# A change to a kernel

A Trainium2 kernel in raw Bass. Each change is traced through the code before it is run; then its result is given, and at the end why.

## The inputs

The reference program's inputs, by name, type and shape:

~~~text
L0_attn_hidden_states: float32 [4, 1024, 128]
L0_attn_Wq: float32 [128, 128]
L0_attn_bq: float32 [128]
L0_attn_Wk: float32 [8, 128]
L0_attn_Wv: float32 [8, 128]
L0_attn_bv: float32 [8]
L0_attn_Wo: float32 [128, 128]
L0_attn_bo: float32 [128]
L0_ffn_w_gate: int32 [384, 128]
L0_ffn_w_up: int32 [384, 128]
L0_ffn_w_down: int32 [128, 384]
L1_attn_Wq: float32 [128, 128]
L1_attn_bq: float32 [128]
L1_attn_Wk: float32 [128, 128]
L1_attn_bk: float32 [128]
L1_attn_Wv: float32 [128, 128]
L1_attn_bv: float32 [128]
L1_attn_Wo: float32 [128, 128]
L1_attn_bo: float32 [128]
L1_attn_beta: float32 [1]
L1_ffn_w_gate: int32 [384, 128]
L1_ffn_w_up: int32 [384, 128]
L1_ffn_w_down: int32 [128, 384]
~~~

## The kernel

This version passes the check below. Parts that the changes do not touch are left out, as marked.

~~~python
import numpy as np
import concourse.bass as bass
from concourse import mybir
from contextlib import ExitStack
F32 = mybir.dt.float32
BF16 = mybir.dt.bfloat16
I32 = mybir.dt.int32
ACT = mybir.ActivationFunctionType
ALU = mybir.AluOpType
AX = mybir.AxisListType
ds = bass.ds
B, T, D = 4, 1024, 128
P = 128
H0, HD = 16, 8
HID, BLK = 384, 3
NT = B * T // P
TPC = 4
CH = TPC * P
NC = B * T // CH
EPS = 1e-5
W_SCALE = float(np.float32(1.0 / 127.0))
Q_SCALE = HD ** -0.5
HG = 2
HPG = H0 // HG
KK = HPG // 2
PAIRS = B * HG
UNITS = 2 * PAIRS
KT = T // P
GROUPS = KT * 2
A_STEPS = TPC * KK * 2
AHEAD = 8
Q_BLOCKS = (0, 1, 2, 0, 1, 0, 1)
K_BLOCKS = (0, 0, 0, 1, 1, 2, 2)
NB = len(Q_BLOCKS)
ROWS = NB * HD
MROWS = 3
W_Q0, W_O0, W_Q1, W_K1, W_V1, W_O1, W_KV0 = range(7)
W_GATE, W_UP, W_DOWN = (7, 16), (10, 19), (13, 22)
NW = 25
def build(nc, x_in, Wq0, bq0, Wk0, Wv0, bv0, Wo0, bo0, wg0, wu0, wd0,
          Wq1, bq1, Wk1, bk1, Wv1, bv1, Wo1, bo1, beta1, wg1, wu1, wd1, out):
    ctx = ExitStack()
    with ctx:
        def sb(name, shape, dt=F32):
            return ctx.enter_context(nc.sbuf_tensor(name, shape, dt))
        def sem(name):
            return ctx.enter_context(nc.semaphore(name))
        q_scr = nc.dram_tensor("q_scr", [3 * HD, PAIRS, KK, 2, T], BF16, kind="Internal").ap()
        k_scr = nc.dram_tensor("k_scr", [NB, B, HG, 32, T], BF16, kind="Internal").ap()
        c_scr = nc.dram_tensor("c_scr", [PAIRS, 2, P, CH], F32, kind="Internal").ap()
        r_scr = nc.dram_tensor("r_scr", [PAIRS, 2, 4, 2, CH], F32, kind="Internal").ap()
        k_rd = k_scr.rearrange("n b g r t -> n (b g) r t")
        xres = sb("xres", [P, NT, D])
        xnT = sb("xnT", [P, B * T])
        wT = sb("wT", [P, NW, D])
        ident = sb("ident", [P, P])
        ones = sb("ones", [P, CH])
        ones_row = sb("ones_row", [MROWS, T], BF16)
        bo_b = sb("bo_b", [P, 2, D])
        cols = sb("cols", [P, 24])
        bq0c, kvbc, bq1c, bk1c, bv1c = (cols[:, n:n + 1] for n in range(5))
        bq1s, bk1s, be = (cols[:, n:n + 1] for n in range(5, 8))
        q_bias, k_bias = cols[:, 8:9], cols[:, 9:10]
        nq_bias, nk_bias, nbe = (cols[:, n:n + 1] for n in range(10, 13))
        dq_b, dk_b = cols[:, 13:14], cols[:, 14:15]
        stats = sb("stats", [P, NT, 6])
        mv = sb("mv", [P, NT, 2])
        rstd = sb("rstd", [P, NT])
        vare = sb("vare", [P, NT])
        tmp32 = sb("tmp32", [P, NT])
        probs = sb("probs", [P, 2, 4, CH])
        xn = probs[:, :, :, :].rearrange("p a b n -> p (a b n)").rearrange("p (n d) -> p n d", d=D)
        v_all = sb("v_all", [P, PAIRS, KT, 2, 32])
        v_st = sb("v_st", [P, 2, KT, 2, 32])
        qa = sb("qa", [P, 2, KK, CH], BF16)
        ka = sb("ka", [P, 2, T], BF16)
        qb = sb("qb", [P, 2, KK, CH], BF16)
        kb = sb("kb", [P, 2, T], BF16)
        mx = sb("mx", [P, 2, 2, KK, TPC, 2])
        negmax = sb("negmax", [P, 2, 2 * KK * TPC])
        nm_rest = sb("nm_rest", [32, P])
        nm_rest2 = sb("nm_rest2", [32, P])
        nm_parts = sb("nm_parts", [32, 2, 3, P], BF16)
        ctx_raw = sb("ctx_raw", [P, 2, CH])
        arena = sb("arena", [P, 44 * 512])
        used = [0]
        def part(words):
            used[0] += words
            assert used[0] <= 44 * 512
            return arena[:, used[0] - words:used[0]]
        w_nat = part(NW * D).rearrange("p (n d) -> p n d", d=D)
        w_int = part(18 * D).bitcast(I32).rearrange("p (n d) -> p n d", d=D)
        kvT = part(T)
        k_rest = part(T)
        k_rest2 = part(T)
        k_parts = part(3 * T // 2).bitcast(BF16).rearrange("p (n t) -> p n t", n=3)
        qf = part(2 * CH).rearrange("p (s t) -> p s t", s=2)
        q_rest = part(2 * CH).rearrange("p (s t) -> p s t", s=2)
        q_rest2 = part(2 * CH).rearrange("p (s t) -> p s t", s=2)
        q_parts = part(3 * CH).bitcast(BF16).rearrange("p (s n t) -> p s n t", s=2, n=3)
        used[0] = 0
        def pair_of(n=1):
            return part(2 * n * CH).rearrange("p (s n t) -> p s n t", s=2, n=n)
        hT = pair_of(BLK)
        act_g = pair_of()
        ctx_in, rec_b, ctxn = pair_of(), pair_of(), pair_of()
# ... lines 107 to 111 left out
        ps = ctx.enter_context(nc.psum_tensor("ps", [P, 8, CH], F32))
        ident_ready = sem("ident_ready")
        consts_ready = sem("consts_ready")
        x_loaded = [sem(f"x_loaded{n}") for n in range(NC)]
        w_loaded = sem("w_loaded")
        wi_loaded = sem("wi_loaded")
        small_loaded = sem("small_loaded")
        kb_ones = sem("kb_ones")
        wz_ready = sem("wz_ready")
        w_cast = sem("w_cast")
        w_turned = sem("w_turned")
        w_ready = sem("w_ready")
        wdiff_ready = sem("wdiff_ready")
        x_biased = sem("x_biased")
# ... lines 126 to 147 left out
        be_exp = sem("be_exp")
        a_in = [sem(f"a_in{n}") for n in range(2)]
        b_in = [sem(f"b_in{n}") for n in range(2)]
        m_in = [sem(f"m_in{n}") for n in range(2)]
        a_scores = sem("a_scores")
        max_taken = sem("max_taken")
        negmax_ready = sem("negmax_ready")
        negmax_turned = sem("negmax_turned")
        nm_step = sem("nm_step")
        b_scores = sem("b_scores")
        exp_done = sem("exp_done")
        pv_done = sem("pv_done")
        ctx_taken = sem("ctx_taken")
# ... lines 161 to 182 left out
        def wait(eng, s, count):
            if not isinstance(count, int) or count > 0:
                eng.wait_ge(s, count)
        def address(eng, *aps):
            for ap in aps:
                if not isinstance(ap.offset, int):
                    eng.compute_val(ap.offset * mybir.dt.size(ap.dtype))
        def pairs(eng, body, first, last):
            for i in range(first):
                body(i)
            with eng.Fori(first, PAIRS - last) as i:
                body(i)
            for i in range(PAIRS - last, PAIRS):
                body(i)
        def batches(eng, body):
            body(0)
            with eng.Fori(1, B) as b:
                body(b)
        @block.sync
        def _(sp):
            for c in range(NC):
                sp.dma_start(xres[:, c * TPC:(c + 1) * TPC, :],
                             x_in.rearrange("b t d -> (b t) d")[c * CH:(c + 1) * CH, :]
                             .rearrange("(n p) d -> p n d", p=P)).then_inc(x_loaded[c], 16)
            sp.wait_ge(k_done, 1)
            for n in range(NB):
                for g in range(HG):
                    sp.dma_start(k_scr[n, :, g, :, :], k_parts[:, K_BLOCKS[n], :]).then_inc(k_stored, 16)
            for c in range(NC):
                b, tc = divmod(c, 2)
                sp.wait_ge(q_low, c + 1)
                for p in range(3):
                    dst = bass.AP(tensor=q_scr.tensor,
                                  offset=p * HD * PAIRS * KK * 2 * T + b * HG * KK * 2 * T + tc * CH,
                                  ap=[[T, H0], [PAIRS * KK * 2 * T, HD], [1, CH]])
                    sp.dma_start(dst, q_parts[:, c % 2, p, :]).then_inc(q_stored[c % 2], 16)
            sp.wait_ge(k_stored, 16 * NB * HG)
            sp.wait_ge(v_all_ready, 8)
            sp.wait_ge(v_ones, 3)
            sp.wait_ge(q_stored[0], 48 * NC // 2)
            sp.wait_ge(q_stored[1], 48 * NC // 2)
            def stacks(q_dst, k_dst, i, par):
                moves = []
                for j in range(2):
                    at = 0
                    for n in (3, 2, 2):
                        moves.append((q_dst[64 * j + at * HD:64 * j + (at + n) * HD, par, :, :],
                                      q_scr[0:n * HD, ds(i, 1), :, j, par * CH:(par + 1) * CH].squeeze(1)))
                        at += n
                    moves.append((k_dst[64 * j:64 * j + ROWS, par, :], k_rd[:, ds(i, 1), 0:HD, :].squeeze(1)))
                address(sp, *(src for _, src in moves))
                return moves
            def load_a(i, par):
                u = 2 * i + par
                moves = stacks(qa, ka, i, par)
                wait(sp, a_scores, A_STEPS * (u - 1))
                for dst, src in moves:
                    sp.dma_start(dst, src).then_inc(a_in[par], 16)
            def load_b(i, par):
                u = 2 * i + par
                moves = stacks(qb, kb, i, par)
                moves.append((v_st[:, par, :, :, :].rearrange("p k s c -> p (k s c)"),
                              v_all[:, ds(i, 1), :, :, :].rearrange("p i k s c -> p (i k s c)")))
                wait(sp, pv_done, GROUPS * (u - 1))
                for dst, src in moves:
                    sp.dma_start(dst, src).then_inc(b_in[par], 16)
            def load_m(i, par):
                u = 2 * i + par
                sp.wait_ge(nm_step, 4 * u + 4)
                for j in range(2):
                    for p in range(3):
                        sp.dma_start(qb[64 * j + ROWS + p:64 * j + ROWS + p + 1, par, :, :],
                                     nm_parts[16 * j:16 * j + 16, par, p, :]).then_inc(m_in[par], 16)
            for i in (0, 1):
                load_a(0, i)
            load_b(0, 0)
            load_a(1, 0)
            load_m(0, 0)
            def during(i):
                load_b(i, 1)
                if not isinstance(i, int) or i + 1 < PAIRS:
                    load_a(i + 1, 1)
                load_m(i, 1)
                if not isinstance(i, int) or i + 1 < PAIRS:
                    load_b(i + 1, 0)
                    if not isinstance(i, int) or i + 2 < PAIRS:
                        load_a(i + 2, 0)
                    load_m(i + 1, 0)
            pairs(sp, during, 1, 2)
            for n in range(2):
                sp.wait_ge(ctx_stored[n], 16 * PAIRS)
            src = bass.AP(tensor=c_scr.tensor, offset=16 * CH,
                          ap=[[32 * CH, 4 * UNITS], [CH, 2], [1, CH]])
            sp.dma_start(sums, src).then_inc(sums_in, 16)
            sp.wait_ge(rsum_ready, 1)
# ... lines 278 to 280 left out
            def load_ctx(b):
                for tc in range(2):
                    moves = []
                    for hg in range(HG):
                        for s in range(2):
                            row = 64 * hg + 32 * s
                            moves.append((ctx_in[row:row + 32, tc, 0, :],
                                          c_rd[ds(2 * b + hg, 1), tc, :, 8 * s:8 * s + 8, :].squeeze(0)))
                            moves.append((rec_b[row:row + 32, tc, 0, :],
                                          r_scr[ds(2 * b + hg, 1), tc, :, s, :].squeeze(0).unsqueeze(1)
                                          .broadcast_to([4, HD, CH])))
                    address(sp, *(src for _, src in moves))
                    wait(sp, ctxn_ready, 2 * b + tc - 1)
                    for dst, src in moves:
                        sp.dma_start(dst, src).then_inc(ctx_loaded[tc], 16)
            batches(sp, load_ctx)
            def store(b):
                for tc in range(2):
                    dst = out[ds(b, 1), tc * CH:(tc + 1) * CH, :].squeeze(0).rearrange("(n p) d -> p n d", p=P)
                    address(sp, dst)
                    sp.wait_ge(x_added[1], 2 * b + tc + 1)
                    sp.dma_start(dst, result[:, tc, :, :]).then_inc(out_stored[tc], 16)
            with sp.Fori(0, B) as b:
                store(b)
            for tc in range(2):
                sp.wait_ge(out_stored[tc], 16 * B)
        @block.gpsimd
        def _(pool):
            nc.gpsimd.memset(ident[:, :], 0.0).then_inc(ident_ready, 1)
            nc.gpsimd.memset(ones[:, :], 1.0).then_inc(consts_ready, 1)
            nc.gpsimd.memset(ones_row[:, :], 1.0).then_inc(consts_ready, 1)
            nc.gpsimd.memset(v_all[:, :, :, :, :], 0.0).then_inc(v_ones, 1)
            pool.wait_ge(ident_ready, 1)
            nc.gpsimd.affine_select(out=ident[:, :], in_=ident[:, :], compare_op=ALU.not_equal, fill=1.0,
                                    base=0, pattern=[[-1, P]], channel_multiplier=1).then_inc(ident_ready, 1)
            pool.wait_ge(v_ones, 1)
            for s in range(2):
                nc.gpsimd.memset(v_all[:, :, :, s, 16 + s:17 + s], 1.0).then_inc(v_ones, 1)
            pool.wait_ge(small_loaded, 16 * 15)
            pool.wait_ge(xn_ready[0], NT)
            for t in range(NT):
                nc.gpsimd.tensor_tensor(xres[:, t, :], xres[:, t, :], bo_b[:, 0, :],
                                        ALU.add).then_inc(x_biased, 1)
            def normalise(b):
                for tc in range(2):
                    pool.wait_ge(ctx_loaded[tc], 128 * b + 128)
                    wait(pool, y_done[0], 2 * b + tc - 1)
                    nc.gpsimd.tensor_tensor(ctxn[:, tc, 0, :], ctx_in[:, tc, 0, :], rec_b[:, tc, 0, :],
                                            ALU.mult).then_inc(ctxn_ready, 1)
            batches(pool, normalise)
            pool.wait_ge(xn_ready[1], NT)
            for t in range(NT):
                nc.gpsimd.tensor_tensor(xres[:, t, :], xres[:, t, :], bo_b[:, 1, :],
                                        ALU.add).then_inc(x_biased, 1)
            def combine(b):
# ... lines 336 to 350 left out
        def _(act):
            act.wait_ge(wz_ready, 1)
            for s, w in ((W_Q0, Wq0), (W_O0, Wo0), (W_Q1, Wq1), (W_K1, Wk1), (W_V1, Wv1), (W_O1, Wo1)):
                act.dma_start(w_nat[:, s, :], w).then_inc(w_loaded, 16)
            act.dma_start(w_nat[0:HD, W_KV0, :], Wk0).then_inc(w_loaded, 16)
            act.dma_start(w_nat[HD:2 * HD, W_KV0, :], Wv0).then_inc(w_loaded, 16)
            for n, (g, u, d) in enumerate(((wg0, wu0, wd0), (wg1, wu1, wd1))):
                at = 9 * n
                act.dma_start(w_int[:, at:at + 3, :], g.rearrange("(n p) d -> p n d", p=P)).then_inc(wi_loaded, 16)
                act.dma_start(w_int[:, at + 3:at + 6, :], u.rearrange("(n p) d -> p n d", p=P)).then_inc(wi_loaded, 16)
                act.dma_start(w_int[:, at + 6:at + 9, :], d.rearrange("p (n d) -> p n d", d=D)).then_inc(wi_loaded, 16)
            def col(v):
                return v.rearrange("(d a) -> d a", a=1)
            act.dma_start(bq0c, col(bq0)).then_inc(small_loaded, 16)
            for b in range(B):
                act.dma_start(cols[32 * b + HD:32 * b + 2 * HD, 1:2], col(bv0)).then_inc(small_loaded, 16)
            act.dma_start(bq1c, col(bq1)).then_inc(small_loaded, 16)
            act.dma_start(bk1c, col(bk1)).then_inc(small_loaded, 16)
            act.dma_start(bv1c, col(bv1)).then_inc(small_loaded, 16)
            for n, v in ((5, bq1), (6, bk1)):
                for j in range(2):
                    with nc.allow_non_contiguous_dma(reason="64 single elements"):
                        act.dma_start(cols[j:P:2, n:n + 1], col(v)[1 - j:P:2, :]).then_inc(small_loaded, 16)
            act.dma_start(be, beta1.partition_broadcast(P)).then_inc(small_loaded, 16)
            act.dma_start(bo_b[:, 0, :], bo0.partition_broadcast(P)).then_inc(small_loaded, 16)
            act.dma_start(bo_b[:, 1, :], bo1.partition_broadcast(P)).then_inc(small_loaded, 16)
            for par in range(2):
                for j in range(2):
                    if par == 0 and j == 0:
                        act.wait_ge(consts_ready, 2)
                    act.dma_start(kb[64 * j + ROWS:64 * j + ROWS + MROWS, par, :],
                                  ones_row[:, :]).then_inc(kb_ones, 16)
            def std(layer):
                act.wait_ge(stats_step[layer], 2 * NT + 1)
                nc.scalar.activation(rstd[:, :], vare[:, :], ACT.Sqrt).then_inc(std_ready[layer], 1)
            def take_xnT(layer):
                for c in range(NC):
                    act.wait_ge(x_turned[layer], c + 1)
                    nc.scalar.copy(xnT[:, c * CH:(c + 1) * CH], ps[:, 2 + c % 2, :]).then_inc(xnT_ready[layer], 1)
# ... lines 390 to 409 left out
            def take_ctx(i, par):
                u = 2 * i + par
                act.wait_ge(pv_done, GROUPS * (u + 1))
                wait(act, ctx_stored[par], 16 * i)
                nc.scalar.copy(ctx_raw[:, par, :], ps[:, 6 + par, :]).then_inc(ctx_taken, 1)
                act.wait_ge(ctx_taken, u + 1)
                act.dma_start(c_scr[ds(i, 1), par, :, :].squeeze(0), ctx_raw[:, par, :]).then_inc(ctx_stored[par], 16)
            def exps(i):
                for g in range(2 * GROUPS):
                    n = 2 * GROUPS * i + g
                    if g == 1 and not (isinstance(i, int) and i == 0):
                        take_ctx(i - 1, 1)
                    if g == GROUPS + 1:
                        take_ctx(i, 0)
                    wait(act, pv_done, n - 1)
                    for k in range(4):
                        act.wait_ge(b_scores, 4 * n + k + 1)
                        nc.scalar.activation(probs[:, g % 2, k, :], ps[:, 4 + k % 2, :],
                                             ACT.Exp).then_inc(exp_done, 1)
            pairs(act, exps, 1, 0)
            take_ctx(PAIRS - 1, 1)
            def silu(layer, tc, b):
                for k in range(BLK):
                    n = BLK * (2 * b + tc) + k
                    act.wait_ge(gate_done[layer], n + 1)
                    wait(act, h_ready[layer], n - 1)
                    s = (BLK * tc + k) % 2
                    nc.scalar.activation(act_g[:, s, 0, :], ps[:, (0, 3)[layer] + 2 * s, :],
                                         ACT.Silu).then_inc(silu_ready[layer], 1)
            def mix0(b):
                for tc in range(2):
                    silu(0, tc, b)
# ... lines 442 to 444 left out
            def mix1(b):
                for tc in range(2):
                    c = 2 * b + tc
                    act.wait_ge(qk1_done, 2 * c + 1)
                    wait(act, pool_step, 6 * (c - 1) if not isinstance(c, int) or c > 1 else 0)
                    nc.scalar.activation(s_q[:, tc, 0, :], ps[:, 0, :], ACT.Sigmoid, bias=q_bias,
                                         scale=be).then_inc(sig_ready, 1)
# ... lines 452 to 462 left out
        def _(dve):
            nc.vector.memset(w_nat[:, W_KV0, :], 0.0)
            nc.vector.memset(cols[:, :], 0.0).then_inc(wz_ready, 1)
            def layer_norm(layer):
                s = stats_step[layer]
                if layer == 0:
                    for t in range(NT):
                        if t % TPC == 0:
                            dve.wait_ge(x_loaded[t // TPC], 16)
                        nc.vector.bn_stats(stats[:, t, :], xres[:, t, :]).then_inc(s, 1)
                dve.wait_ge(s, NT)
# ... lines 474 to 492 left out
            dve.wait_ge(wi_loaded, 16 * 6)
            nc.vector.tensor_scalar(w_nat[:, 7:NW, :], w_int[:, :, :], W_SCALE, None, ALU.mult).then_inc(w_cast, 1)
            layer_norm(0)
            for n, s in enumerate((W_Q1, W_K1)):
                dve.wait_ge(w_ready, 1)
                v = wT[:, s, :].rearrange("p (h e) -> p h e", e=2)
                t = mx[:, n, :, :, :, :].rearrange("p j k t h -> p (j k t h)")
                nc.vector.tensor_tensor(t, v[:, :, 0], v[:, :, 1], ALU.subtract).then_inc(wdiff_ready, 1)
                dve.wait_ge(wdiff_ready, 3 * n + 1)
                nc.vector.tensor_copy(v[:, :, 0], t).then_inc(wdiff_ready, 1)
                nc.vector.tensor_scalar(v[:, :, 1], t, -1.0, None, ALU.mult).then_inc(wdiff_ready, 1)
            dve.wait_ge(be_exp, 1)
            nc.vector.tensor_tensor(dq_b, bq1c, bq1s, ALU.subtract).then_inc(be_step, 1)
# ... lines 506 to 525 left out
            for h in range(2):
                dve.wait_ge(v_turned, h + 1)
                src = ps[:, 6 + h, :].rearrange("p (k b c) -> p b k c", b=B, c=32)[:, :, :, HD:2 * HD]
                for s in range(2):
                    for g in range(HG):
                        nc.vector.tensor_copy(v_all[:, g:PAIRS:HG, 4 * h:4 * h + 4, s, HD * s:HD * s + HD],
                                              src).then_inc(v_all_ready, 1)
            for c in range(NC):
# ... lines 534 to 542 left out
                nc.vector.tensor_tensor(q_rest2[:, s, :], q_rest[:, s, :], q_parts[:, s, 1, :],
                                        ALU.subtract).then_inc(q_r2, 1)
                dve.wait_ge(q_r2, c + 1)
                nc.vector.tensor_copy(q_parts[:, s, 2, :], q_rest2[:, s, :]).then_inc(q_low, 1)
            def max_step(a, pos):
                par, s = divmod(pos, A_STEPS)
                tt, kk, half = s // (2 * KK), s // 2 % KK, s % 2
                dve.wait_ge(a_scores, a + 1)
                slot = 2 * (pos % 2)
                if s == 0:
                    wait(dve, negmax_ready, a // A_STEPS - 1 if isinstance(a, int) else 0)
                nc.vector.tensor_reduce(mx[:, par, :, kk, tt, half], ps[:, slot:slot + 2, :], AX.X,
                                        ALU.max).then_inc(max_taken, 1)
            def negate_max(a, par, u):
                dve.wait_ge(max_taken, a + 1)
                wait(dve, negmax_turned, u - 1)
                nc.vector.tensor_reduce(negmax[:, par, :],
                                        mx[:, par, :, :, :, :].rearrange("p j k t h -> p (j k t) h"),
                                        AX.X, ALU.max, negate=True).then_inc(negmax_ready, 1)
            def split_max(i, par):
                u = 2 * i + par
                src = ps[0:32, 6 + par, 0:P]
                dve.wait_ge(negmax_turned, u + 1)
                wait(dve, m_in[par], 96 * i)
                nc.vector.tensor_copy(nm_parts[:, par, 0, :], src).then_inc(nm_step, 1)
                dve.wait_ge(nm_step, 4 * u + 1)
                nc.vector.tensor_tensor(nm_rest[:, :], src, nm_parts[:, par, 0, :],
                                        ALU.subtract).then_inc(nm_step, 1)
                dve.wait_ge(nm_step, 4 * u + 2)
                nc.vector.tensor_copy(nm_parts[:, par, 1, :], nm_rest[:, :]).then_inc(nm_step, 1)
                dve.wait_ge(nm_step, 4 * u + 3)
                nc.vector.tensor_tensor(nm_parts[:, par, 2, :], nm_rest[:, :], nm_parts[:, par, 1, :],
                                        ALU.subtract).then_inc(nm_step, 1)
            START = A_STEPS + AHEAD
            for a in range(START):
                max_step(a, a)
                if a == A_STEPS - 1:
                    negate_max(a, 0, 0)
                if a == A_STEPS + 3:
                    split_max(0, 0)
            def maxima(i):
                for g in range(2 * GROUPS):
                    for r in range(2):
                        x = START + 2 * g + r
                        a = 2 * A_STEPS * i + x
                        if isinstance(a, int) and a >= UNITS * A_STEPS:
                            continue
                        max_step(a, x % (2 * A_STEPS))
                        if x % A_STEPS == A_STEPS - 1:
                            n = x // A_STEPS
                            negate_max(a, n % 2, 2 * i + n)
                    if g == 13:
                        split_max(i, 1)
                    if g == 29 and not (isinstance(i, int) and i + 1 >= PAIRS):
                        split_max(i + 1, 0)
            pairs(dve, maxima, 1, 1)
            dve.wait_ge(sums_in, 16)
            nc.vector.reciprocal(rsum, sums).then_inc(rsum_ready, 1)
            def hidden(layer, tc, b):
                wait(dve, y_done[layer], 2 * b + tc - 1)
                for k in range(BLK):
                    n = BLK * (2 * b + tc) + k
                    s = (BLK * tc + k) % 2
                    dve.wait_ge(up_done[layer], n + 1)
                    dve.wait_ge(silu_ready[layer], n + 1)
                    nc.vector.tensor_tensor(hT[:, tc, k, :], act_g[:, s, 0, :],
                                            ps[:, (1, 4)[layer] + 2 * s, :], ALU.mult).then_inc(h_ready[layer], 1)
            def add_y(layer, tc, b):
                c = 2 * b + tc
                dve.wait_ge(y_done[layer], c + 1)
                tiles = xres[:, ds(8 * b + 4 * tc, TPC), :]
                y = ps[:, (4 + tc, 7)[layer], :].rearrange("p (n d) -> p n d", d=D)
                if layer == 1:
# ... lines 616 to 625 left out
            def mix0(b):
                hidden(0, 0, b)
                if not (isinstance(b, int) and b == 0):
                    add_y(0, 1, b - 1)
                hidden(0, 1, b)
                add_y(0, 0, b)
# ... lines 632 to 635 left out
            def linear_attention(b, tc):
# ... lines 637 to 643 left out
                dve.wait_ge(kv_ready, 2 * c + 2)
                wait(dve, pool_step, 6 * (c - 1) if not isinstance(c, int) or c > 1 else 0)
                wait(dve, scans, 4 * c)
                for dst, k in ((c_kv, kv), (c_kvn, kvn), (c_k, s_k), (c_kn, s_kn)):
# ... lines 648 to 650 left out
            def divide(b, tc):
                c = 2 * b + tc
                dve.wait_ge(pool_step, 6 * c + 5)
                nc.vector.reciprocal(p4[:, tc, 0, :], p3[:, tc, 0, :]).then_inc(rden_ready, 1)
                dve.wait_ge(pool_step, 6 * c + 6)
                dve.wait_ge(rden_ready, c + 1)
                wait(dve, y_done[1], c - 1)
                nc.vector.tensor_tensor(attn[:, tc, 0, :], p1[:, tc, 0, :], p4[:, tc, 0, :],
                                        ALU.mult).then_inc(attn_ready, 1)
            def mix1(b):
                for tc in range(2):
                    linear_attention(b, tc)
                    hidden(1, tc, b)
                    divide(b, tc)
                    if tc == 1:
                        add_y(1, 0, b)
                    elif not (isinstance(b, int) and b == 0):
                        add_y(1, 1, b - 1)
# ... lines 669 to 671 left out
        def _(pe):
            def turn(dst, src):
                return nc.tensor.transpose(dst, src, ident[:, :])
            pe.wait_ge(ident_ready, 2)
            pe.wait_ge(w_loaded, 16 * 8)
            pe.wait_ge(wz_ready, 1)
            for g in range((NW + 3) // 4):
# ... lines 679 to 681 left out
                for n in range(4 * g, min(4 * g + 4, NW)):
                    last = turn(ps[:, g % 2, (n % 4) * D:(n % 4 + 1) * D], w_nat[:, n, :])
                last.then_inc(w_turned, 1)
            def turn_xn(layer):
                for c in range(NC):
                    pe.wait_ge(xn_ready[layer], TPC * (c + 1))
                    wait(pe, xnT_ready[layer], c - 1)
                    for n in range(TPC):
                        last = turn(ps[:, 2 + c % 2, n * P:(n + 1) * P], xn[:, TPC * c + n, :])
                    last.then_inc(x_turned[layer], 1)
            turn_xn(0)
            pe.wait_ge(w_ready, (NW + 3) // 4)
            pe.wait_ge(xnT_ready[0], NC)
            for h in range(2):
                for b in range(B):
                    last = nc.tensor.matmul(ps[32 * b:32 * b + 32, 6 + h, :], wT[:, W_KV0, 0:32],
                                            xnT[:, b * T + h * CH:b * T + (h + 1) * CH], start=True, stop=True)
                last.then_inc(kv_proj, 1)
            def project_q(c):
                wait(pe, q_f32, c - 1)
                nc.tensor.matmul(ps[:, 4 + c % 2, :], wT[:, W_Q0, :], xnT[:, c * CH:(c + 1) * CH],
                                 start=True, stop=True).then_inc(q_proj, 1)
            for c in range(2):
                project_q(c)
            pe.wait_ge(kvT_ready, 2)
            for h in range(2):
                for n in range(4):
                    k = 4 * h + n
                    last = turn(ps[:, 6 + h, n * P:(n + 1) * P], kvT[:, k * P:(k + 1) * P])
                last.then_inc(v_turned, 1)
            for c in range(2, NC):
                project_q(c)
            pe.wait_ge(kb_ones, 64)
            pe.wait_ge(q_f32, NC)
            def a_step(a, pos, loads):
                par, s = divmod(pos, A_STEPS)
                tt, kk, half = s // (2 * KK), s // 2 % KK, s % 2
                if s == 0:
                    pe.wait_ge(a_in[par], 128 * (loads + 1))
                wait(pe, max_taken, a - 1)
                for j in range(2):
                    rows = slice(64 * j, 64 * j + ROWS)
                    last = nc.tensor.matmul(ps[:, 2 * (pos % 2) + j, :],
                                            qa[rows, par, kk, tt * P:(tt + 1) * P],
                                            ka[rows, par, half * CH:(half + 1) * CH], start=True, stop=True)
                last.then_inc(a_scores, 1)
            def turn_max(i, par):
                u = 2 * i + par
                pe.wait_ge(negmax_ready, u + 1)
                wait(pe, ctx_taken, u - 1)
                turn(ps[0:32, 6 + par, 0:P], negmax[:, par, :]).then_inc(negmax_turned, 1)
            def b_pair(i, g, k2):
                n = 2 * GROUPS * i + g
                par, u_g = divmod(g, GROUPS)
                kt, slot = divmod(u_g, 2)
                if u_g == 0 and k2 == 0:
                    pe.wait_ge(b_in[par], 144 * (i + 1))
                    pe.wait_ge(m_in[par], 96 * (i + 1))
                for j in range(2):
                    wait(pe, exp_done, 4 * n + 2 * k2 + j - 1)
                    rows = slice(64 * j, 64 * j + ROWS + MROWS)
                    nc.tensor.matmul(ps[:, 4 + j, :], kb[rows, par, kt * P:(kt + 1) * P],
                                     qb[rows, par, 2 * slot + k2, :], start=True, stop=True
                                     ).then_inc(b_scores, 1)
            def pv(i, g):
                n = 2 * GROUPS * i + g
                par, u_g = divmod(g, GROUPS)
                kt, slot = divmod(u_g, 2)
                pe.wait_ge(exp_done, 4 * n + 4)
                if u_g == 0:
                    pe.wait_ge(nm_step, 4 * (2 * i + par) + 4)
                for q in range(4):
                    last = nc.tensor.matmul(ps[32 * q:32 * q + 32, 6 + par, :], v_st[:, par, kt, slot, :],
                                            probs[:, g % 2, q, :], start=(u_g == 0), stop=(u_g == GROUPS - 1))
                last.then_inc(pv_done, 1)
            for a in range(START_A):
                a_step(a, a, 0)
                if a == A_STEPS + 2:
                    turn_max(0, 0)
            def main(i):
                for g in range(2 * GROUPS):
                    b_pair(i, g, 0)
                    if g > 0:
                        pv(i, g - 1)
                    elif not (isinstance(i, int) and i == 0):
                        pv(i - 1, 2 * GROUPS - 1)
                    b_pair(i, g, 1)
                    if g == 13:
                        turn_max(i, 1)
                    if g == 29 and not (isinstance(i, int) and i + 1 >= PAIRS):
                        turn_max(i + 1, 0)
                    for r in range(2):
                        x = START_A + 2 * g + r
                        a = 2 * A_STEPS * i + x
                        if isinstance(a, int) and a >= UNITS * A_STEPS:
                            continue
                        a_step(a, x % (2 * A_STEPS), i + 1)
            pairs(pe, main, 1, 1)
            pv(PAIRS - 1, 2 * GROUPS - 1)
            def gate_up(layer, tc, b):
                rhs = xnT[:, ds(T * b + CH * tc, CH)]
                for k in range(BLK):
                    n = BLK * (2 * b + tc) + k
                    s = (BLK * tc + k) % 2
                    g_bank, u_bank = ((0, 1), (3, 4))[layer]
                    wait(pe, silu_ready[layer], n - 1)
                    nc.tensor.matmul(ps[:, g_bank + 2 * s, :], wT[:, W_GATE[layer] + k, :], rhs,
                                     start=True, stop=True).then_inc(gate_done[layer], 1)
                    wait(pe, h_ready[layer], n - 1)
                    nc.tensor.matmul(ps[:, u_bank + 2 * s, :], wT[:, W_UP[layer] + k, :], rhs,
                                     start=True, stop=True).then_inc(up_done[layer], 1)
            def project(layer, tc, b, mixed, w_out, mixed_ready):
                c = 2 * b + tc
# ... lines 795 to 798 left out
                for n in range(TPC):
# ... lines 800 to 803 left out
                    last = nc.tensor.matmul(dst, mixed[:, tc, 0, n * P:(n + 1) * P], wT[:, w_out, :],
                                            start=False, stop=True)
                last.then_inc(y_done[layer], 1)
            pe.wait_ge(ctx_taken, UNITS)
            def mix0(b):
                gate_up(0, 0, b)
                if not (isinstance(b, int) and b == 0):
                    project(0, 1, b - 1, ctxn, W_O0, ctxn_ready)
                gate_up(0, 1, b)
                project(0, 0, b, ctxn, W_O0, ctxn_ready)
# ... lines 814 to 818 left out
            def qkv(b, tc):
                c = 2 * b + tc
                rhs = xnT[:, ds(T * b + CH * tc, CH)]
                wait(pe, sig_ready, 4 * c - 2 if not isinstance(c, int) or c else 0)
                nc.tensor.matmul(ps[:, 0, :], wT[:, W_Q1, :], rhs, start=True, stop=True).then_inc(qk1_done, 1)
                wait(pe, sig_ready, 4 * c)
                nc.tensor.matmul(ps[:, 1, :], wT[:, W_K1, :], rhs, start=True, stop=True).then_inc(qk1_done, 1)
                wait(pe, kv_ready, 2 * c)
                nc.tensor.matmul(ps[:, 2, :], wT[:, W_V1, :], rhs, start=True, stop=True).then_inc(v1_done, 1)
            def mix1(b):
                for tc in range(2):
                    qkv(b, tc)
                    gate_up(1, tc, b)
                    if tc == 1:
                        project(1, 0, b, attn, W_O1, attn_ready)
                    elif not (isinstance(b, int) and b == 0):
                        project(1, 1, b - 1, attn, W_O1, attn_ready)
            batches(pe, mix1)
            project(1, 1, B - 1, attn, W_O1, attn_ready)
START_A = A_STEPS + AHEAD
_INS = ['L0_attn_hidden_states', 'L0_attn_Wq', 'L0_attn_bq', 'L0_attn_Wk', 'L0_attn_Wv', 'L0_attn_bv',
# ... lines 840 to 842 left out
def kernel(**inputs):
# ... lines 844 to 849 left out
    for name in _INS:
        a = _np.ascontiguousarray(inputs[name])
        arrays[f"in_{name}_dram"] = a
        args.append(nc.dram_tensor(f"in_{name}_dram", a.shape, _mybir.dt.from_np(a.dtype), kind="ExternalInput").ap())
    args.append(nc.dram_tensor("out_0_dram", (B, T, D), F32, kind="ExternalOutput").ap())
# ... lines 855 to 858 left out
~~~

## The check

Each version is built for the chip and then run in the instruction-level simulator with its race detector on. The run must end, and the outputs must be finite and agree with the reference within bounds. A version can fail by a data race, a semaphore race, a deadlock, NaN or inf, wrong values, a read of memory that it has not written, or a refusal by the build. The simulator fills memory that was never written with NaN and refuses most reads of bytes that still belong to an earlier tile. The race detector takes semaphore waits and drains, with what follows from them, as order. Queue order serves between TensorE's matmuls and transposes, except in the row-tile case below; on another engine it does not order a compute instruction's write after an earlier compute instruction's read, whatever the distance. It also counts as data races, when nothing orders them, two engines on one PSUM bank and 32-partition quadrant, reads included; two matmuls from different row tiles of one tiling mode into one bank and quadrant; and two Pool instructions in which different Q7 cores both read or both write the same 16 partitions, the cores being counted from each operand's start partition. A wait on an engine's compute instruction covers its earlier compute instructions. Most reads of SBUF or PSUM bytes last written under another tensor's name are refused, padding included.

## Change 1, to the kernel above

~~~diff
--- before.py
+++ after.py
@@ -22,16 +22,14 @@
 Q_SCALE = HD ** -0.5
 HG = 2
 HPG = H0 // HG
-KK = HPG // 2
 PAIRS = B * HG
 UNITS = 2 * PAIRS
 KT = T // P
 GROUPS = KT * 2
-A_STEPS = TPC * KK * 2
+A_STEPS = TPC * HPG
 AHEAD = 8
-Q_BLOCKS = (0, 1, 2, 0, 1, 0, 1)
-K_BLOCKS = (0, 0, 0, 1, 1, 2, 2)
-NB = len(Q_BLOCKS)
+K_BLOCKS = (0, 0, 0, 1, 1, 1, 2, 2, 2)
+NB = len(K_BLOCKS)
 ROWS = NB * HD
 MROWS = 3
 W_Q0, W_O0, W_Q1, W_K1, W_V1, W_O1, W_KV0 = range(7)
@@ -45,7 +43,7 @@
             return ctx.enter_context(nc.sbuf_tensor(name, shape, dt))
         def sem(name):
             return ctx.enter_context(nc.semaphore(name))
-        q_scr = nc.dram_tensor("q_scr", [3 * HD, PAIRS, KK, 2, T], BF16, kind="Internal").ap()
+        q_scr = nc.dram_tensor("q_scr", [3 * HD, PAIRS, HPG, T], BF16, kind="Internal").ap()
         k_scr = nc.dram_tensor("k_scr", [NB, B, HG, 32, T], BF16, kind="Internal").ap()
         c_scr = nc.dram_tensor("c_scr", [PAIRS, 2, P, CH], F32, kind="Internal").ap()
         r_scr = nc.dram_tensor("r_scr", [PAIRS, 2, 4, 2, CH], F32, kind="Internal").ap()
@@ -70,14 +68,13 @@
         tmp32 = sb("tmp32", [P, NT])
         probs = sb("probs", [P, 2, 4, CH])
         xn = probs[:, :, :, :].rearrange("p a b n -> p (a b n)").rearrange("p (n d) -> p n d", d=D)
-        v_all = sb("v_all", [P, PAIRS, KT, 2, 32])
         v_st = sb("v_st", [P, 2, KT, 2, 32])
-        qa = sb("qa", [P, 2, KK, CH], BF16)
+        qa = sb("qa", [P, 2, HPG, CH], BF16)
         ka = sb("ka", [P, 2, T], BF16)
-        qb = sb("qb", [P, 2, KK, CH], BF16)
+        qb = sb("qb", [P, 2, HPG, CH], BF16)
         kb = sb("kb", [P, 2, T], BF16)
-        mx = sb("mx", [P, 2, 2, KK, TPC, 2])
-        negmax = sb("negmax", [P, 2, 2 * KK * TPC])
+        negmax = sb("negmax", [P, 2, HPG, TPC])
+        w_diff = sb("w_diff", [P, 2, D // 2])
         nm_rest = sb("nm_rest", [32, P])
         nm_rest2 = sb("nm_rest2", [32, P])
         nm_parts = sb("nm_parts", [32, 2, 3, P], BF16)
@@ -97,6 +94,7 @@
         qf = part(2 * CH).rearrange("p (s t) -> p s t", s=2)
         q_rest = part(2 * CH).rearrange("p (s t) -> p s t", s=2)
         q_rest2 = part(2 * CH).rearrange("p (s t) -> p s t", s=2)
+        v_all = part(PAIRS * KT * 64).rearrange("p (i k s c) -> p i k s c", i=PAIRS, k=KT, s=2)
         q_parts = part(3 * CH).bitcast(BF16).rearrange("p (s n t) -> p s n t", s=2, n=3)
         used[0] = 0
         def pair_of(n=1):
@@ -116,6 +114,7 @@
         w_loaded = sem("w_loaded")
         wi_loaded = sem("wi_loaded")
         small_loaded = sem("small_loaded")
+        stack_zeros = sem("stack_zeros")
         kb_ones = sem("kb_ones")
         wz_ready = sem("wz_ready")
         w_cast = sem("w_cast")
@@ -151,7 +150,6 @@
         m_in = [sem(f"m_in{n}") for n in range(2)]
         a_scores = sem("a_scores")
         max_taken = sem("max_taken")
-        negmax_ready = sem("negmax_ready")
         negmax_turned = sem("negmax_turned")
         nm_step = sem("nm_step")
         b_scores = sem("b_scores")
@@ -213,8 +211,8 @@
                 sp.wait_ge(q_low, c + 1)
                 for p in range(3):
                     dst = bass.AP(tensor=q_scr.tensor,
-                                  offset=p * HD * PAIRS * KK * 2 * T + b * HG * KK * 2 * T + tc * CH,
-                                  ap=[[T, H0], [PAIRS * KK * 2 * T, HD], [1, CH]])
+                                  offset=(p * HD * PAIRS + b * HG) * HPG * T + tc * CH,
+                                  ap=[[T, H0], [PAIRS * HPG * T, HD], [1, CH]])
                     sp.dma_start(dst, q_parts[:, c % 2, p, :]).then_inc(q_stored[c % 2], 16)
             sp.wait_ge(k_stored, 16 * NB * HG)
             sp.wait_ge(v_all_ready, 8)
@@ -222,14 +220,9 @@
             sp.wait_ge(q_stored[0], 48 * NC // 2)
             sp.wait_ge(q_stored[1], 48 * NC // 2)
             def stacks(q_dst, k_dst, i, par):
-                moves = []
-                for j in range(2):
-                    at = 0
-                    for n in (3, 2, 2):
-                        moves.append((q_dst[64 * j + at * HD:64 * j + (at + n) * HD, par, :, :],
-                                      q_scr[0:n * HD, ds(i, 1), :, j, par * CH:(par + 1) * CH].squeeze(1)))
-                        at += n
-                    moves.append((k_dst[64 * j:64 * j + ROWS, par, :], k_rd[:, ds(i, 1), 0:HD, :].squeeze(1)))
+                q_src = q_scr[:, ds(i, 1), :, par * CH:(par + 1) * CH].squeeze(1)
+                moves = [(q_dst[24 * n:24 * n + 24, par, :, :], q_src) for n in range(3)]
+                moves.append((k_dst[0:ROWS, par, :], k_rd[:, ds(i, 1), 0:HD, :].squeeze(1)))
                 address(sp, *(src for _, src in moves))
                 return moves
             def load_a(i, par):
@@ -249,10 +242,10 @@
             def load_m(i, par):
                 u = 2 * i + par
                 sp.wait_ge(nm_step, 4 * u + 4)
-                for j in range(2):
-                    for p in range(3):
-                        sp.dma_start(qb[64 * j + ROWS + p:64 * j + ROWS + p + 1, par, :, :],
-                                     nm_parts[16 * j:16 * j + 16, par, p, :]).then_inc(m_in[par], 16)
+                for p in range(MROWS):
+                    sp.dma_start(qb[ROWS + p:ROWS + p + 1, par, :, :],
+                                 nm_parts[:, par, p, :]).then_inc(m_in[par], 16)
+            sp.wait_ge(kb_ones, 32)
             for i in (0, 1):
                 load_a(0, i)
             load_b(0, 0)
@@ -309,6 +302,8 @@
             nc.gpsimd.memset(ident[:, :], 0.0).then_inc(ident_ready, 1)
             nc.gpsimd.memset(ones[:, :], 1.0).then_inc(consts_ready, 1)
             nc.gpsimd.memset(ones_row[:, :], 1.0).then_inc(consts_ready, 1)
+            for stack in (qa, ka, qb, kb):
+                nc.gpsimd.memset(stack[:].bitcast(F32), 0.0).then_inc(stack_zeros, 1)
             nc.gpsimd.memset(v_all[:, :, :, :, :], 0.0).then_inc(v_ones, 1)
             pool.wait_ge(ident_ready, 1)
             nc.gpsimd.affine_select(out=ident[:, :], in_=ident[:, :], compare_op=ALU.not_equal, fill=1.0,
@@ -374,12 +369,10 @@
             act.dma_start(be, beta1.partition_broadcast(P)).then_inc(small_loaded, 16)
             act.dma_start(bo_b[:, 0, :], bo0.partition_broadcast(P)).then_inc(small_loaded, 16)
             act.dma_start(bo_b[:, 1, :], bo1.partition_broadcast(P)).then_inc(small_loaded, 16)
+            act.wait_ge(consts_ready, 2)
+            act.wait_ge(stack_zeros, 4)
             for par in range(2):
-                for j in range(2):
-                    if par == 0 and j == 0:
-                        act.wait_ge(consts_ready, 2)
-                    act.dma_start(kb[64 * j + ROWS:64 * j + ROWS + MROWS, par, :],
-                                  ones_row[:, :]).then_inc(kb_ones, 16)
+                act.dma_start(kb[ROWS:ROWS + MROWS, par, :], ones_row[:, :]).then_inc(kb_ones, 16)
             def std(layer):
                 act.wait_ge(stats_step[layer], 2 * NT + 1)
                 nc.scalar.activation(rstd[:, :], vare[:, :], ACT.Sqrt).then_inc(std_ready[layer], 1)
@@ -496,7 +489,7 @@
             for n, s in enumerate((W_Q1, W_K1)):
                 dve.wait_ge(w_ready, 1)
                 v = wT[:, s, :].rearrange("p (h e) -> p h e", e=2)
-                t = mx[:, n, :, :, :, :].rearrange("p j k t h -> p (j k t h)")
+                t = w_diff[:, n, :]
                 nc.vector.tensor_tensor(t, v[:, :, 0], v[:, :, 1], ALU.subtract).then_inc(wdiff_ready, 1)
                 dve.wait_ge(wdiff_ready, 3 * n + 1)
                 nc.vector.tensor_copy(v[:, :, 0], t).then_inc(wdiff_ready, 1)
@@ -546,24 +539,16 @@
                 nc.vector.tensor_copy(q_parts[:, s, 2, :], q_rest2[:, s, :]).then_inc(q_low, 1)
             def max_step(a, pos):
                 par, s = divmod(pos, A_STEPS)
-                tt, kk, half = s // (2 * KK), s // 2 % KK, s % 2
+                tt, h = divmod(s, HPG)
                 dve.wait_ge(a_scores, a + 1)
                 slot = 2 * (pos % 2)
-                if s == 0:
-                    wait(dve, negmax_ready, a // A_STEPS - 1 if isinstance(a, int) else 0)
-                nc.vector.tensor_reduce(mx[:, par, :, kk, tt, half], ps[:, slot:slot + 2, :], AX.X,
-                                        ALU.max).then_inc(max_taken, 1)
-            def negate_max(a, par, u):
-                dve.wait_ge(max_taken, a + 1)
-                wait(dve, negmax_turned, u - 1)
-                nc.vector.tensor_reduce(negmax[:, par, :],
-                                        mx[:, par, :, :, :, :].rearrange("p j k t h -> p (j k t) h"),
-                                        AX.X, ALU.max, negate=True).then_inc(negmax_ready, 1)
+                nc.vector.tensor_reduce(negmax[:, par, h, tt:tt + 1], ps[:, slot:slot + 2, :], AX.XY,
+                                        ALU.max, negate=True).then_inc(max_taken, 1)
             def split_max(i, par):
                 u = 2 * i + par
                 src = ps[0:32, 6 + par, 0:P]
                 dve.wait_ge(negmax_turned, u + 1)
-                wait(dve, m_in[par], 96 * i)
+                wait(dve, m_in[par], 48 * i)
                 nc.vector.tensor_copy(nm_parts[:, par, 0, :], src).then_inc(nm_step, 1)
                 dve.wait_ge(nm_step, 4 * u + 1)
                 nc.vector.tensor_tensor(nm_rest[:, :], src, nm_parts[:, par, 0, :],
@@ -576,8 +561,6 @@
             START = A_STEPS + AHEAD
             for a in range(START):
                 max_step(a, a)
-                if a == A_STEPS - 1:
-                    negate_max(a, 0, 0)
                 if a == A_STEPS + 3:
                     split_max(0, 0)
             def maxima(i):
@@ -588,9 +571,6 @@
                         if isinstance(a, int) and a >= UNITS * A_STEPS:
                             continue
                         max_step(a, x % (2 * A_STEPS))
-                        if x % A_STEPS == A_STEPS - 1:
-                            n = x // A_STEPS
-                            negate_max(a, n % 2, 2 * i + n)
                     if g == 13:
                         split_max(i, 1)
                     if g == 29 and not (isinstance(i, int) and i + 1 >= PAIRS):
@@ -711,37 +691,35 @@
                 last.then_inc(v_turned, 1)
             for c in range(2, NC):
                 project_q(c)
-            pe.wait_ge(kb_ones, 64)
+            pe.wait_ge(kb_ones, 32)
             pe.wait_ge(q_f32, NC)
             def a_step(a, pos, loads):
                 par, s = divmod(pos, A_STEPS)
-                tt, kk, half = s // (2 * KK), s // 2 % KK, s % 2
+                tt, h = divmod(s, HPG)
                 if s == 0:
-                    pe.wait_ge(a_in[par], 128 * (loads + 1))
+                    pe.wait_ge(a_in[par], 64 * (loads + 1))
                 wait(pe, max_taken, a - 1)
-                for j in range(2):
-                    rows = slice(64 * j, 64 * j + ROWS)
-                    last = nc.tensor.matmul(ps[:, 2 * (pos % 2) + j, :],
-                                            qa[rows, par, kk, tt * P:(tt + 1) * P],
-                                            ka[rows, par, half * CH:(half + 1) * CH], start=True, stop=True)
+                for half in range(2):
+                    last = nc.tensor.matmul(ps[:, 2 * (pos % 2) + half, :], qa[:, par, h, tt * P:(tt + 1) * P],
+                                            ka[:, par, half * CH:(half + 1) * CH], start=True, stop=True)
                 last.then_inc(a_scores, 1)
             def turn_max(i, par):
                 u = 2 * i + par
-                pe.wait_ge(negmax_ready, u + 1)
+                pe.wait_ge(max_taken, A_STEPS * (u + 1))
                 wait(pe, ctx_taken, u - 1)
-                turn(ps[0:32, 6 + par, 0:P], negmax[:, par, :]).then_inc(negmax_turned, 1)
+                turn(ps[0:32, 6 + par, 0:P], negmax[:, par, :, :].rearrange("p h t -> p (h t)")
+                     ).then_inc(negmax_turned, 1)
             def b_pair(i, g, k2):
                 n = 2 * GROUPS * i + g
                 par, u_g = divmod(g, GROUPS)
                 kt, slot = divmod(u_g, 2)
                 if u_g == 0 and k2 == 0:
-                    pe.wait_ge(b_in[par], 144 * (i + 1))
-                    pe.wait_ge(m_in[par], 96 * (i + 1))
+                    pe.wait_ge(b_in[par], 80 * (i + 1))
+                    pe.wait_ge(m_in[par], 48 * (i + 1))
                 for j in range(2):
                     wait(pe, exp_done, 4 * n + 2 * k2 + j - 1)
-                    rows = slice(64 * j, 64 * j + ROWS + MROWS)
-                    nc.tensor.matmul(ps[:, 4 + j, :], kb[rows, par, kt * P:(kt + 1) * P],
-                                     qb[rows, par, 2 * slot + k2, :], start=True, stop=True
+                    nc.tensor.matmul(ps[:, 4 + j, :], kb[:, par, kt * P:(kt + 1) * P],
+                                     qb[:, par, 4 * slot + 2 * k2 + j, :], start=True, stop=True
                                      ).then_inc(b_scores, 1)
             def pv(i, g):
                 n = 2 * GROUPS * i + g
@@ -756,7 +734,7 @@
                 last.then_inc(pv_done, 1)
             for a in range(START_A):
                 a_step(a, a, 0)
-                if a == A_STEPS + 2:
+                if a == A_STEPS + 1:
                     turn_max(0, 0)
             def main(i):
                 for g in range(2 * GROUPS):
~~~

### Trace

1. The hunks in order.
 - Constants: `KK`, `Q_BLOCKS` go; `A_STEPS = TPC * HPG`; `K_BLOCKS` has nine entries, so `NB` = 9 and `ROWS` = 72.
 - `q_scr` becomes `[24, PAIRS, HPG, T]`.
 - SBUF: `v_all` leaves as a tensor, `qa`/`qb` hold 8 heads, `mx` goes, `negmax` is `[P, 2, HPG, TPC]`, `w_diff` is new.
 - Arena: `v_all` is a part between `q_rest2` and `q_parts`.
 - Semaphores: `stack_zeros` added, `negmax_ready` removed.
 - SP: q store offsets, `stacks`, `load_m`, a new wait on `kb_ones`.
 - Pool: four memsets of the stacks.
 - Act: wait on `stack_zeros`, two ones DMAs.
 - DVE: `w_diff` as scratch, `max_step` reduces over XY into `negmax`, `negate_max` removed, `m_in` count 48.
 - PE: `a_step`, `turn_max`, `b_pair` use all 128 rows; counts 64, 80, 48, 32; first `turn_max` at `A_STEPS + 1`.

2. Space. Arena first life: 3200 + 2304 + 3·1024 + 1536 + 3·1024 = 13184 words, `v_all` takes 8·8·64 = 4096 to 17280, `q_parts` 1536 to 18816, under 22528. SBUF tensors per partition: `v_all` −16384 B, `qa` and `qb` +8192 B each, `mx` −512 B, `w_diff` +512 B. The net is 0.

3. Does `v_all` in the arena collide with second-life buffers? First-life parts are disjoint. The printed second-life parts reach word 7168; lines 107 to 111 are left out, so any later one may cover 13184 to 17280. The last reads of `v_all` are the `load_b` DMAs into `v_st`. PE waits `b_in[par]` before `pv`; Act's `take_ctx` waits `pv_done`; SP waits `ctx_stored[n], 16 * PAIRS` before writing `sums`. PE's layer phase begins after `pe.wait_ge(ctx_taken, UNITS)`, and the Pool and DVE uses follow `ctx_loaded`, `up_done` or `sums_in`. Every printed second-life write is therefore after the last `v_all` read. The early Pool memset of `v_all` touches only its own words.

4. Indexing of `v_all` as a view: `v_all[:, g:PAIRS:HG, 4 * h:4 * h + 4, s, ...]` needs stepped slicing of a view, which `col(v)[1 - j:P:2, :]` already uses; `ds(i, 1)` on a view is used by `q_scr`. Merging `i k s c` covers strides 512, 64, 32, 1, hence 512 contiguous words. It fits.

5. Stores to scratch. Part p, batch b: offset `(p * HD * PAIRS + b * HG) * HPG * T + tc * CH`, steps T over 16 heads and `PAIRS * HPG * T` over 8 dims. Head 8 lands at 8T, which is the start of pair b·2+1. Correct. K stores: 9·2 DMAs, and SP waits `16 * NB * HG` = 288.

6. Stack contents. Query rows 24n..24n+23 hold parts 0, 1, 2; key rows hold `K_BLOCKS[3n..3n+2]` = n. Row 24n+8p+d multiplies query part p with key part n, so all nine products appear once each. Shapes: `[24, 8, 512]` to `[24, 8, 512]`, and `[9, 8, 1024]` to `[72, 1024]`.

7. Who writes rows 72 to 127, now read by `qa[:, par, h, ...]` and its fellows? The Pool memset `stack[:].bitcast(F32)` zeroes all 128 rows: `qa` last dim 512 bf16 becomes 256 words. `kb` rows 72..74 then get ones, `qb` rows 72..74 the maxima; the rest stay zero, so padding contributes 0·0 and no NaN.

8. Are the memsets ordered with the DMAs and matmuls? Act waits `stack_zeros, 4`, then issues two DMAs on `kb_ones`. SP waits `kb_ones, 32` before its first `load_a`, and PE waits 32 before `a_step`. The total is exactly 32, so each wait means both DMAs landed, and through Act that all memsets ended. The Trainium skill says only a DMA's full increment shows its data has landed; 32 is full for both. Can it deadlock? Act before this point waits only `wz_ready`, `consts_ready` and `stack_zeros`; Pool issues the memsets before any wait. No cycle forms.

9. DMA counts. `stacks` gives 4 moves: `a_in` 64 per load. `load_b` adds one: 80. `load_m` has 3: 48. Unit 0 waits 64, unit 2 (x = 64, `loads` = 1 in `main(0)`) 128, the last par 0 unit 14 waits 512. The next `load_a` on that parity waits `a_scores, 32 * (u - 1)`, after PE passed the earlier wait, so no foreign increment can fill it. `load_b` waits `pv_done` likewise, and `load_m` stands behind `load_b` on SP. `split_max` waits `48 * i`: all earlier loads of that parity.

10. A scores. Step s = 8·tt + h; halves go to banks 2·(pos%2) and +1. PE waits `max_taken, a - 1`, which covers the reduce of step a−2 on the same banks. The reduce takes `[128, 2, 512]` over XY to `negmax[:, par, h, tt:tt+1]`, one value per partition, with one PSUM input and an SBUF output. It is the negated maximum over 1024 keys. The operands are legal.

11. `negate_max` is gone, with `wait(dve, negmax_turned, u - 1)`. Can unit u+2 overwrite `negmax` before the transpose of unit u has read it? Unit 2 starts at a = 64; `turn_max(0, 0)` is issued after a = 33. `turn_max(i, 1)` at g = 13 precedes x = 66, and unit 2i+3 starts at x = 96 (g = 28). `turn_max(i + 1, 0)` at g = 29 precedes the following trip's x = 64 at g = 12. `max_step` waits `a_scores, a + 1`, an increment of a later PE matmul. A wait on an engine's compute instruction covers its earlier compute instructions, and TensorE completes in program order by the Trainium skill, so the transpose has read. The removed wait is replaced by this chain.

12. The transpose's own wait: `max_taken, A_STEPS * (u + 1)`. At a = 33, PE needs 32, already implied by `a_step(33)` waiting 32. In `main(i)` at g = 13 it needs 64i+64, and PE has issued steps through 64i+65. At g = 29 it needs 64i+96 with steps through 64i+97 issued. DVE's `split_max` at g = 13 comes after x = 67; PE issues the turn, then 66 and 67, without needing the split. Prologue: DVE takes 35, then splits; PE issues the turn before 34. No cycle there. Last trip: a ≥ 512 is skipped, and the g = 29 call is skipped by its condition, consistently on both engines.

13. PSUM on banks 6 and 7: the turn still waits `ctx_taken, u - 1`, and `pv` at `u_g == 0` still waits `nm_step`. Moving the first turn one step earlier leaves it behind `max_taken` 32, which lies after DVE's copies to `v_all` from bank 6. All score matmuls now use one full row tile.

14. Maxima layout: `negmax` rearranged `(h t)` gives transposed row 4h+t; a DMA of `[32, 128]` to `qb[72+p, par, :, :]` puts it at head h, column 128t. 4096 elements each side. `b_pair` picks head `4 * slot + 2 * k2 + j`, the order formerly made by pairing. `probs` index 2·k2+j and `pv` agree with that.

15. `w_diff[:, n, :]` is `[P, 64]`, written by the subtract before the copy; the `wdiff_ready, 3 * n + 1` wait remains. No printed line still names `mx`, `KK` or `negmax_ready`; left-out lines cannot be checked.

16. Weighing: no fault found in counts, order, layout or space. The riskiest new access is the `negmax` overwrite without its own wait, closed by `dve.wait_ge(a_scores, a + 1)` behind the PE transpose. Small remaining risks are the builder's handling of `bitcast` on a 4-D view and the XY reduce. The forecast is a pass.

Verdict before the run: it passes the check (chance of passing: 85 in 100).

### Result

The version passed the check.

## Why change 1 passed

A near version failed with a data race:

~~~text
RaceCondition: Serialization hazard (Pool instruction with Q7 core 4 writing SBUF partitions 64-79 then Pool instruction with Q7 core 0 writing SBUF partitions 64-79): the earlier instruction is Pool instruction #6 and engine Pool is only synchronized with Pool instructions through #4 when the current instruction issues; two Q7 cores both reading, or both writing, the same 16 SBUF partitions at the same time can corrupt data and hang the Pool engine (seen on trn2 hardware). Make the Pool engine wait for the earlier instruction's completion before it issues the current one.
Earlier instruction:
[cut]
~~~

From that version to this one:

~~~diff
--- before.py
+++ after.py
@@ -304,5 +304,5 @@
             nc.gpsimd.memset(ones_row[:, :], 1.0).then_inc(consts_ready, 1)
             for stack in (qa, ka, qb, kb):
-                nc.gpsimd.memset(stack[64:P], 0.0).then_inc(stack_zeros, 1)
+                nc.gpsimd.memset(stack[:].bitcast(F32), 0.0).then_inc(stack_zeros, 1)
             nc.gpsimd.memset(v_all[:, :, :, :, :], 0.0).then_inc(v_ones, 1)
             pool.wait_ge(ident_ready, 1)
~~~

The easiest place to break was the group of Pool memsets added for the padding rows, issued back to back with no Pool wait before them. The line that keeps it right is `nc.gpsimd.memset(stack[:].bitcast(F32), 0.0)`.

The deciding rule comes from the message: two Q7 cores must not both write the same 16 SBUF partitions in Pool instructions that nothing orders. Cores are counted from the operand's start partition, and the buffers need not be the same. The hazard is real on trn2.

`stack[:]` starts at partition 0, as `ident`, `ones`, `ones_row` and `v_all` do. Core 4 therefore has partitions 64-79 in every memset that reaches them.

The near version wrote `stack[64:P]`, which gave partitions 64-79 to core 0. An earlier full-height memset had given them to core 4, exactly the two cores in the message. The cut message does not name the pair; `ones[:, :]` followed by the `qa` memset is likely. Zeroing from row 64 would have covered the padding rows 72 to 127, so only the start partition was at fault.

Consumers are ordered by `act.wait_ge(stack_zeros, 4)` and then `kb_ones`, 32, on SP and PE.

The trace in hindsight. Steps 7 and 8 came nearest to the deciding line: they showed that the memsets cover all 128 rows and finish before the first DMA or matmul on the stacks. Neither compared the memsets with their Pool neighbours or counted Q7 cores from the start partition, so the risk that broke the near version stayed untested. Step 16 ranked the `negmax` overwrite as riskiest; its chain in step 11 holds on recount. The pass settles the doubts about `bitcast` and the XY reduce in the build and simulator. Steps 3 and 15 rest partly on left-out lines, as they say.

To carry over. When Pool memsets are added beside others with no wait between them, compare the operands' start partitions, even for different buffers: a start at 64 beside a full-height write from 0 gives the same 16 partitions to two Q7 cores.
